# A change to a kernel

A Trainium2 kernel in Tile. Each change is traced through the code before it is run; then its result is given, and at the end why.

## The inputs

From the reference program:

~~~python
kernel_name = 'mk_adaln_d1_jaxref_r4_69b49a'
~~~

The reference program's inputs, by name, type and shape:

~~~text
L0_attn_out: float32 [4, 2048, 256]
L0_attn_Ww: float32 [256, 256]
L0_attn_Wr: float32 [256, 256]
L0_attn_decay: float32 [4]
L0_attn_log_alpha: float32 [4]
L0_ffn_w1_w: float32 [1024, 256]
L0_ffn_w1_s: float32 [1024]
L0_ffn_w2_w: float32 [1024, 256]
L0_ffn_w2_s: float32 [1024]
L0_ffn_h1_w: float32 [1024, 1024]
L0_ffn_h1_s: float32 [1024]
L0_ffn_h2_w: float32 [1024, 1024]
L0_ffn_h2_s: float32 [1024]
L0_ffn_w3_w: float32 [256, 1024]
L0_ffn_w3_s: float32 [256]
L0_c: float32 [4, 256]
L0_wmod: float32 [256, 1536]
~~~

## The kernel

This version passes the check below. Parts that the changes do not touch are left out, as marked.

~~~python
from contextlib import ExitStack, contextmanager
import numpy as np
import concourse.bass as bass
import concourse.tile as tile
from concourse import mybir
from concourse._compat import with_exitstack
F32 = mybir.dt.float32
FR = mybir.dt.float32r
BF = mybir.dt.bfloat16
U16 = mybir.dt.uint16
I32 = mybir.dt.int32
AF = mybir.ActivationFunctionType
ALU = mybir.AluOpType
AX = mybir.AxisListType
PSUM = bass.MemoryType.PSUM
DRAM = bass.MemoryType.DRAM
P = 128
C = 64
K = 32
IDENT = 0
KEPT = 128
DIFF, STRICT, PROW, TAIL = (KEPT + n for n in (0, 64, 128, 192))
NCONST = KEPT + 193
# ... lines 24 to 34 left out
def over(ap, dim, n):
    shape = list(ap.shape)
    shape.insert(dim, n)
    return ap.unsqueeze(dim).to_broadcast(shape)
class Engine:
    def __init__(self, eng):
        self.eng, self.last = eng, None
    def __getattr__(self, name):
        make = getattr(self.eng, name)
        def call(*args, **kwargs):
            made = make(*args, **kwargs)
            self.last = made.ins
            return made
        return call
@with_exitstack
def adaln_block_kernel(ctx: ExitStack, tc: tile.TileContext, x_in, ww, wr, decay, log_alpha, w1, w2, h1, h2, w3, scol,
                       s3, c_t, wmod, consts, out):
    nc = tc.nc
    B, T, D = x_in.shape
    H = decay.shape[0]
    HID = w1.shape[1]
    NK, NH = D // P, HID // P
    NS = T // C
    NP = NS // 2
    N = 2 * B * C
    EPS = 1e-5
    pe, dve, act, pool, sp = (Engine(e) for e in (nc.tensor, nc.vector, nc.scalar, nc.gpsimd, nc.sync))
    engines = (pe, dve, act, pool, sp)
    @contextmanager
    def stage():
        with ExitStack() as stack:
            for e in engines:
                if e.last is not None:
                    stack.enter_context(tc.issue_after(e.last))
            yield
    cp = ctx.enter_context(tc.tile_pool(name="const", bufs=1))
    ps2 = ctx.enter_context(tc.tile_pool(name="ps2", bufs=2, space=PSUM))
    ps1 = ctx.enter_context(tc.tile_pool(name="ps1", bufs=1, space=PSUM))
    pf = ctx.enter_context(tc.tile_pool(name="pf", bufs=3, space=PSUM))
    dp = ctx.enter_context(tc.tile_pool(name="dram", bufs=1, space=DRAM))
    kept = cp.tile([P, KEPT], F32, name="kept")
    ident = kept[:, IDENT:IDENT + P]
    wwT = cp.tile([P, NK, D], F32, name="wwT")
    wrT = cp.tile([P, 2, NK, D], F32, name="wrT")
    sc = cp.tile([P, 4, NH], F32, name="sc")
    LT = cp.tile([P, 4, C], F32, name="LT")
    NLT = cp.tile([P, 4, C], F32, name="NLT")
    gpT = cp.tile([P, 2, C], F32, name="gpT")
    gtail = cp.tile([P, H], F32, name="gtail")
    gC = cp.tile([P, 2], F32, name="gC")
    mod = cp.tile([P, 4, 2, D], F32, name="mod")
    modT = cp.tile([P, 4, B], F32, name="modT")
    half = cp.tile([P, 8], F32, name="half")
    SA, CA, GA, GB = range(4)
    fw1 = cp.tile([P, NK, HID], FR, name="fw1")
    fw2 = cp.tile([P, NK, HID], FR, name="fw2")
    fw3 = cp.tile([P, NH, D], FR, name="fw3")
    flag = cp.tile([1, 1], I32, name="flag")
    ys = [cp.tile([P, 2, D], F32, name=f"y{n}") for n in range(6)]
    rks = [cp.tile([P, 2, D], F32, name=f"rk{n}") for n in range(2)]
    keys = [cp.tile([P, 2, 2, 2, C + 1], F32, name=f"keys{n}") for n in range(2)]
    vs = [cp.tile([P, 2, D], F32, name=f"v{n}") for n in range(2)]
    rkgs = [cp.tile([P, 2, 2, 2, C], F32, name=f"rkg{n}") for n in range(2)]
    xns = [t.rearrange("q p n b t -> q (p n b t)").rearrange("q (n d) -> q n d", n=2) for t in rkgs]
    wkgs = [cp.tile([P, 2, D], F32, name=f"wkg{n}") for n in range(2)]
    hid = cp.tile([P, 2, D], F32, name="hid")
    IT = cp.tile([P, 2, 8, C], F32, name="IT")
    E = cp.tile([P, 2, 8, C], F32, name="E")
    S = cp.tile([P, 2, 4, C], F32, name="S")
    U = cp.tile([P, K, K], F32, name="U")
    Z = cp.tile([P, 16, K], F32, name="Z")
    Dm = cp.tile([P, 2, 8, K], F32, name="Dm")
    d1 = dp.tile([4, 2, 8, K, K], F32, name="d1")
    d2 = dp.tile([K, 4, 2, 8, K], F32, name="d2")
    fhs = [dp.tile([NH, P, NH, P], F32, name=f"fh{n}") for n in range(2)]
# ... lines 110 to 113 left out
    ap = ctx.enter_context(tc.tile_pool(name="att", bufs=1))
    st = ctx.enter_context(tc.tile_pool(name="stats", bufs=2))
    def move(out, in_):
        sp.dma_start(out=out, in_=in_)
    def heads(t):
        return t.rearrange("q n (a d) -> q (n a) d", d=C)
    def load(s):
        for b in range(2):
            move(out=ys[s % 6][C * b:C * b + C], in_=x_in[b::2, s * C:(s + 1) * C, :].rearrange("q t d -> t q d"))
    def moments(x):
        mv = st.tile([P, 2, 2], F32, tag="mv", name="mv")
        for n in range(2):
            bs = st.tile([P, 6], F32, tag="bs", name="bs")
            dve.bn_stats(bs, x[:, n, :])
            dve.bn_aggr(mv[:, n, :], bs)
        rs = st.tile([P, 2], F32, tag="rs", name="rs")
# ... lines 130 to 132 left out
    def local_hidden(s, hid):
        x = ys[s % 6]
        mv, rs = moments(x)
        for n in range(2):
            dve.scalar_tensor_tensor(hid[:, n, :], x[:, n, :], mv[:, n, 0:1], mod[:, CA, n, :], ALU.subtract, ALU.mult)
        for n in range(2):
            dve.scalar_tensor_tensor(hid[:, n, :], hid[:, n, :], rs[:, n:n + 1], mod[:, SA, n, :], ALU.mult, ALU.add)
        sq = ap.tile([P, 2, D], F32, tag="sq", name="sq")
        act.activation(sq, hid, AF.Square)
        return sq
    def local_sizes(sq):
        rn = st.tile([P, 8], F32, tag="rn", name="rn")
        dve.tensor_reduce(rn, heads(sq), AX.X, ALU.add)
        dve.tensor_scalar(rn, rn, 1e-24, None, ALU.max)
        pool.tensor_tensor(rn, rn, half, ALU.pow)
        return rn
    def local_units(s, hid, rn):
        pool.tensor_tensor(heads(rks[s % 2]), heads(hid), over(rn, 2, C), ALU.mult)
    def local_residual(s, hid):
        x = ys[s % 6]
        t = ap.tile([P, 2, D], F32, tag="tmp", name="gh")
        pool.tensor_tensor(t, hid, mod[:, GA], ALU.mult)
        pool.tensor_tensor(x, x, t, ALU.add)
    def local_keys(s, hid):
        key, rk = keys[s % 2], rks[s % 2]
        tp = ps2.tile([P, 2, 2, 2, P], F32, tag="a2", name="tp")
        for a, src in enumerate((hid, rk)):
            for p in range(2):
                for n in range(2):
                    pe.transpose(tp[:, a, p, n, :], src[:, n, p * P:(p + 1) * P], ident)
        hT = ap.tile([P, 2, 2, P], F32, tag="hT", name="hT")
        act.copy(hT[:, :, 0, :], tp[:, 0, :, 0, :])
        act.copy(hT[:, :, 1, :].rearrange("q p (b t) -> q p b t", t=C)[:, :, ::-1, :],
                 tp[:, 0, :, 1, :].rearrange("q p (b t) -> q p b t", t=C))
        k4, old = (t.rearrange("q p n b t -> q (p n b) t") for t in (key, keys[1 - s % 2]))
        if s > 0:
            dve.tensor_copy(k4[:, :, 0:1], old[:, :, C:C + 1])
        act.copy(k4[:, :, 1:C + 1], tp[:, 1].rearrange("q p n (b t) -> q (p n b) t", t=C))
        return hT
    def local_reads(s):
        pool.tensor_tensor(rkgs[s % 2].rearrange("q p n b t -> q p (n b) t"),
                           keys[s % 2].rearrange("q p n b t -> q p (n b) t")[:, :, :, 1:C + 1], over(gpT, 2, 4), ALU.mult)
    def local_shift(s):
        rk, wkg = rks[s % 2], wkgs[s % 2]
        for b in range(2):
            if s > 0:
                move(out=wkg[C * b:C * b + 1], in_=rks[1 - s % 2][C * b + C - 1:C * b + C])
            move(out=wkg[C * b + 1:C * b + C], in_=rk[C * b:C * b + C - 1])
    def local_writes(s):
        w4 = wkgs[s % 2].rearrange("q n (a d) -> q n a d", d=C)
        pool.tensor_tensor(w4, w4, over(over(gtail, 1, 2), 3, C), ALU.mult)
    def local_values(s, hT):
        vp = ps1.tile([P, 2, D], F32, tag="a1", name="vp")
        for n in range(2):
            for k in range(NK):
                pe.matmul(vp[:, n, :], lhsT=hT[:, k, n, :], rhs=wwT[:, k, :], start=k == 0, stop=k == NK - 1)
        act.copy(vs[s % 2], vp)
    def local_grams():
        Gs = []
        for i in range(2):
            G = ps2.tile([P, 2, 2, 256], F32, tag="a2", name="G")
# ... lines 194 to 201 left out
        def masked(to, i, at, by):
            g4 = Gs[i].rearrange("q h p m -> q (h p) m")[:, :, 0:2 * (C + 1)].rearrange("q a (n t) -> q a n t", t=C + 1)
            dve.tensor_tensor(to[:, i].rearrange("q (a n) t -> q a n t", n=2), g4[:, :, :, at:at + C], over(by, 2, 2),
                              ALU.mult)
# ... lines 206 to 220 left out
    def local_inverse(j):
        n, w = j // 2 + 1, K - 1 - j
        t = ap.tile([P, 16, K], F32, tag="zt", name="zt")
# ... lines 224 to 226 left out
    def local_blocks():
        dst = d2.rearrange("(c g) x s u i -> g (x s u) c i", g=2)
        for g in range(2):
            move(out=dst[g], in_=Z[C * g:C * g + C])
        E4 = E.rearrange("q s (a n) i -> q (s a) n i", n=2)
        for b in range(2):
            for k in range(2):
                for n in range(2):
                    r = slice(C * (b ^ n) + K * k, C * (b ^ n) + K * k + K)
                    move(out=E4[r, :, n, K * k:K * k + K],
                         in_=d2[:, 2 * b + k].rearrange("j s (a n) i -> j (s a) n i", n=2)[:, :, n, :])
    def local_diagonal():
        E4, D4 = (t.rearrange("q s (a n) i -> q (s a) n i", n=2) for t in (E, Dm))
        dve.transpose(D4[:, :, 0, :], E4[:, :, 0, 0:K])
        for b in range(2):
            dve.transpose(D4[C * b:C * b + K, :, 1, :], E4[C * (1 - b):C * (1 - b) + K, :, 1, 0:K])
    def local_merge1():
        yp = ps2.tile([P, 2, 512], F32, tag="a2", name="yp")
        for i in range(2):
            for u in range(8):
                for b in range(2):
                    a, e, n, m = C * b, C * (b ^ u % 2), u % 2, (4 * i + u // 2) * K
                    pe.matmul(yp[e + K:e + C, n, m:m + K], lhsT=E[a:a + K, i, u, K:C], rhs=Dm[a:a + K, i, u, :],
                              start=True, stop=True)
        Y = ap.tile([P, 2, 8, K], F32, tag="Y", name="Y")
        for b in range(2):
            r = slice(C * b + K, C * b + C)
            act.copy(Y.rearrange("q s (a n) i -> q n (s a) i", n=2)[r],
                     yp[r, :, 0:8 * K].rearrange("q n (a i) -> q n a i", i=K))
        return Y
    def local_merge2(Y):
        ep = ps1.tile([P, 2, 8, K], F32, tag="a1", name="ep")
        for i in range(2):
            for u in range(8):
                for b in range(2):
                    a = C * b
                    pe.matmul(ep[a:a + K, i, u, :], lhsT=Y[a + K:a + C, i, u, :], rhs=E[a + K:a + C, i, u, K:C],
                              start=True, stop=True)
        for b in range(2):
            r = slice(C * b, C * b + K)
            act.copy(E[r, :, :, K:C], ep[r])
    UNITS = [(p, n, h, b) for p in range(2) for n in range(2) for h in range(2) for b in range(2)]
    BY_NH = [(p, n, h, b) for p in range(2) for b in range(2) for n in range(2) for h in range(2)]
    BY_NB = [(p, n, h, b) for p in range(2) for h in range(2) for n in range(2) for b in (1, 0)]
    def at(p, h):
        return slice(P * p + C * h, P * p + C * h + C)
    def rec_state(s):
        key, rkg, v = keys[s % 2], rkgs[s % 2], vs[s % 2]
        R = ps2.tile([P, 2, 512], F32, tag="a2", name="R")
        O = ps2.tile([P, 2, 512], F32, tag="a2", name="O")
        for p, n, h, b in UNITS:
            r, m = slice(C * h, C * h + C), (2 * n + p) * C
            e = C * (b ^ n)
            pe.matmul(R[e:e + C, h, m:m + C], lhsT=key[r, p, n, b, 0:C], rhs=S[r, b, 2 * p + n, :], start=True, stop=True)
        for p, n, h, b in BY_NH:
            r, o, m = slice(C * h, C * h + C), C * (h ^ n), (2 * p + b) * C
            pe.matmul(O[o:o + C, n, m:m + C], lhsT=S[r, b, 2 * p + n, :], rhs=rkg[r, p, n, b, :], start=True, stop=True)
        by = "q n (p h e) -> q h (n p) e"
        dve.tensor_tensor(v.rearrange(by, p=2, h=2), v.rearrange(by, p=2, h=2),
                          R[:, :, 0:256].rearrange("q h (m e) -> q h m e", e=C), ALU.subtract)
        oT = ap.tile([P, 4, 2, C], F32, tag="oT", name="oT")
        act.copy(oT.rearrange("q (p n) b t -> q n p (b t)", n=2), O[:, :, 0:256].rearrange("q n (p c) -> q n p c", p=2))
        return oT
    def rec_values(s):
        v = vs[s % 2]
        V = ps2.tile([P, 2, 512], F32, tag="a2", name="V")
        for p, n, h, b in BY_NB:
            q, e, u = slice(C * b, C * b + C), C * (b ^ n), 4 * h + 2 * p + n
            pe.matmul(V[q, n, at(p, h)], lhsT=E[e:e + C, s % 2, u, :], rhs=v[e:e + C, n, at(p, h)], start=True, stop=True)
        vn = ap.tile([P, 2, D], F32, tag="vn", name="vn")
        act.copy(vn, V[:, :, 0:D])
        return vn
    def rec_update(s, vn, oT):
        wkg = wkgs[s % 2]
        new = ps2.tile([P, 2, 2, 256], F32, tag="a2", name="new")
        OI, SS = new[:, :, 0, :], new[:, :, 1, :]
        for p, n, h, b in UNITS:
            q, m = slice(C * b, C * b + C), (2 * p + n) * C
            pe.matmul(SS[C * h:C * h + C, b, m:m + C], lhsT=wkg[q, n, at(p, h)], rhs=vn[q, n, at(p, h)],
                      start=True, stop=True)
        for p, n, h, b in UNITS:
            q, o, u, m = slice(C * b, C * b + C), C * (h ^ n), 4 * h + 2 * p + n, (2 * p + n) * C
            pe.matmul(OI[o:o + C, b, m:m + C], lhsT=vn[q, n, at(p, h)], rhs=IT[q, s % 2, u, :], start=True, stop=True)
        for p in range(2):
            m = slice(2 * p, 2 * p + 2)
            dve.scalar_tensor_tensor(S[:, :, m, :].rearrange("q b m e -> q b (m e)"),
                                     S[:, :, m, :].rearrange("q b m e -> q b (m e)"), gC[:, p:p + 1],
                                     SS[:, :, p * P:(p + 1) * P], ALU.mult, ALU.add)
        new4 = OI.rearrange("q b (m t) -> q m b t", t=C)
        if oT is None:
            oT = ap.tile([P, 4, 2, C], F32, tag="oT", name="oT")
            dve.tensor_copy(oT, new4)
        else:
            dve.tensor_tensor(oT, new4, oT, ALU.add)
        return oT
    def rec_out(s, oT):
        y = ys[s % 6]
        ap_ = ps1.tile([P, 2, D], F32, tag="a1", name="ap_")
        for n in range(2):
            for p in range(2):
                pe.matmul(ap_[:, n, :], lhsT=oT[:, 2 * p + n].rearrange("q b t -> q (b t)"), rhs=wrT[:, n, p, :],
                          start=p == 0, stop=p == 1)
        t = ap.tile([P, 2, D], F32, tag="tmp", name="ga")
        dve.tensor_tensor(t, ap_, mod[:, GA], ALU.mult)
        pool.tensor_tensor(y, y, t, ALU.add)
    def split(to, a, eng=None):
        act.copy(to[0], a)
        (eng or dve).tensor_tensor(to[1], a, to[0].bitcast(F32), ALU.subtract)
    def ffn_norm(s, xn=None):
        y = ys[s % 6]
        mv, rs = moments(y)
        xn = ap.tile([P, 2, D], F32, tag="xn", name="xn") if xn is None else xn
        for n in range(2):
            dve.tensor_scalar(xn[:, n, :], y[:, n, :], mv[:, n, 0:1], rs[:, n:n + 1], ALU.subtract, ALU.mult)
        return xn
    def ffn_turn(s, xn, hs, exact):
        tp = ps1.tile([P, NK, 2, P], F32, tag="a1", name="tpf")
        for k in range(NK):
            for n in range(2):
                pe.transpose(tp[:, k, n, :], xn[:, n, k * P:(k + 1) * P], ident)
        half_ = slice(s % 2 * B * C, (s % 2 + 1) * B * C)
        hm = ap.tile([P, NK, B * C], F32, tag="hm", name="hm") if exact else hs[:, :, 0, half_]
        for k in range(NK):
            for b in range(B):
                act.activation(hm[:, k, C * b:C * b + C], tp[:, k, b // 2, C * (b % 2):C * (b % 2) + C],
                               AF.Identity, bias=modT[:, k, b:b + 1], scale=modT[:, 2 + k, b:b + 1])
        if exact:
            split([hs[:, :, 0, half_], hs[:, :, 1, half_]], hm)
    class Ffn:
        GATED, GELU, LAST = 16, 64, 8
        UNITS = GATED + GELU + LAST
        def __init__(self, g, hs, fp, exact):
            self.g, self.a, self.fp, self.exact = g, hs, fp, exact
            self.parts = 2 if exact else 1
            self.next, self.new = None, {}
        def run(self):
            for o in range(NH):
                yield from self.gated(o)
            for layer in range(2):
                for o in range(NH):
                    yield from self.hidden(layer, o)
            for i in range(2):
                for n in range(2):
                    yield from self.last(i, n)
        def ring(self, k):
            return self.fp.tile([P, k, P], FR if self.exact else F32, tag="w", name="w", bufs=3)
        def fetch(self, src, o):
            t = self.ring(src.shape[0] // P)
            move(out=t, in_=src[:, o:o + P].rearrange("(k p) o -> p k o", p=P))
            return t
        def acts(self, o):
            if o == 0:
                self.next = self.fp.tile([P, NH, self.parts, N], FR if self.exact else F32, tag="act", name="act")
            to = self.next[:, o, 0, :]
            if self.exact:
                to = self.fp.tile([P, N], F32, tag="raw", name="raw", bufs=3)
            return to
        def done(self, o, to, eng=None):
            if self.exact:
                split([self.next[:, o, 0, :], self.next[:, o, 1, :]], to, eng)
            if o == NH - 1:
                self.a = self.next
        def product(self, ps, w, units):
            count = w.shape[1] * self.parts
            for m in range(count):
                k, i = divmod(m, self.parts)
                pe.matmul(ps, lhsT=w[:, k, :], rhs=self.a[:, k, i, :], start=m == 0, stop=m == count - 1)
                if (m + 1) * units % count == 0 and m < count - 1:
                    yield
        def gated(self, o):
            pair = []
            for w, src in ((fw1, w1), (fw2, w2)):
                ps = pf.tile([P, N], F32, tag="f", name="ps1")
                w = w[:, :, o * P:o * P + P] if self.exact else self.fetch(src, o * P)
                yield from self.product(ps, w, 1)
                pair.append(ps)
                if len(pair) == 1:
                    sg = self.fp.tile([P, N], F32, tag="sg", name="sg", bufs=2)
                    act.activation(sg, ps, AF.Silu, scale=sc[:, 0, o:o + 1])
                    yield
            to = self.acts(o)
            dve.scalar_tensor_tensor(to, pair[1], sc[:, 1, o:o + 1], sg, ALU.mult, ALU.mult)
            self.done(o, to, pool)
            yield
        def hidden(self, layer, o):
            ps = pf.tile([P, N], F32, tag="f", name="ps2")
            if self.exact:
                w = self.ring(NH)
                move(out=w.bitcast(F32), in_=fhs[layer][o])
            else:
                w = self.fetch((h1, h2)[layer], o * P)
            yield from self.product(ps, w, 4)
            to = self.acts(o)
            act.activation(to, ps, AF.Gelu, scale=sc[:, 2 + layer, o:o + 1])
            self.done(o, to)
            yield
        def last(self, i, n):
            if n == 0:
                self.ps = pf.tile([P, 2, D], F32, tag="f", name="ps3")
            at_ = slice((2 * i + n) * P, (2 * i + n + 1) * P)
            for d in (0,) if self.exact else range(0, D, P):
                w = fw3 if self.exact else self.fetch(w3, d)
                count = NH * self.parts
                for m in range(count):
                    k, j = divmod(m, self.parts)
                    pe.matmul(self.ps[:, n, d:d + w.shape[2]], lhsT=self.a[:, k, j, at_], rhs=w[:, k, :],
                              start=m == 0, stop=m == count - 1)
                    if d == 0 and m == count // 2 - 1:
                        yield
            end = self.g == NP - 1 and i == 1
            if n == 1 or end:
                m = slice(n, n + 1) if end else slice(0, 2)
                t = ap.tile([P, 2, D], F32, tag="gb", name="gb")
                dve.tensor_tensor(t[:, m], self.ps[:, m], mod[:, GB, m], ALU.mult)
                self.new[i] = t, m
                if end or self.g == NP - 1:
                    self.store(i, dve)
            yield
        def store(self, i, eng):
            (t, m), s = self.new[i], 2 * self.g + i
            y = ys[s % 6]
            eng.tensor_tensor(y[:, m], y[:, m], t[:, m], ALU.add)
            for b in range(2):
                rows = out[b::2, s * C:(s + 1) * C, :].rearrange("q t d -> t q d")
                move(out=rows[:, m], in_=y[C * b:C * b + C, m])
    with tc.tile_pool(name="setup", bufs=1) as su:
        cT = su.tile([P, NK, B], F32, name="cT")
        move(out=cT, in_=c_t.rearrange("(k p) b -> p k b", p=P))
        wmv = wmod.rearrange("(k p) o -> p k o", p=P)
        wm = [su.tile([P, NK, 2 * D], F32, name=f"wm{n}") for n in range(3)]
        move(out=wm[0], in_=wmv[:, :, 0:2 * D])
        load(0)
        dec = su.tile([P, 2, H], F32, name="dec")
        move(out=dec[:, 0, :], in_=decay.partition_broadcast(P))
        sk = su.tile([P, NCONST - KEPT], F32, name="sk")
        move(out=sk, in_=consts[:, KEPT:NCONST])
        load(1)
        move(out=kept, in_=consts[:, 0:KEPT])
        for j in (1, 2):
            move(out=wm[j], in_=wmv[:, :, 2 * j * D:2 * (j + 1) * D])
        move(out=wwT, in_=ww.rearrange("(k p) o -> p k o", p=P))
        fws = [dp.tile(list(w.shape), F32, name=f"fw{n}") for n, w in enumerate((w1, w2, w3))]
        parts = [(t, k) for t in (fw1, fw2) for k in range(NK)] + [(fw3, k) for k in range(0, NH, 4)]
        layers = [(n, k) for n in range(2) for k in range(NH)]
        staged = []
        def copy_layer(n, k, eng):
            eng.dma_start(out=fhs[n][:, :, k, :],
                          in_=(h1, h2)[n].rearrange("(k p) (o c) -> k o p c", p=P, c=P)[k])
        def fetch(m):
            t = su.tile([P, HID], F32, tag="st", name="st", bufs=12)
            staged.append(t)
            n, k = layers[m]
            act.dma_start(out=t, in_=(h1, h2)[n][P * k:P * k + P, :])
        bad = pf.tile([1, 512], F32, tag="f", name="bad")
        ones = su.tile([P, 1], BF, name="ones")
        dve.memset(ones, 1.0)
        count = len(parts) + len(layers)
        def inspect(n):
            if n < len(parts):
                t, k = parts[n]
                src = t[:, k:k + 1024 // t.shape[2], :].bitcast(U16).rearrange("q k o -> q (k o)")
            else:
                src = staged[n - len(parts)].bitcast(U16)
            low = su.tile([P, 1024], BF, tag="low", name="low", bufs=3)
            act.copy(low, src.rearrange("q (o e) -> q o e", e=2)[:, :, 0])
            for m in range(2):
                pe.matmul(bad, lhsT=ones, rhs=low[:, 512 * m:512 * m + 512], start=n == 0 and m == 0,
                          stop=n == count - 1 and m == 1)
        scT = su.tile([P, NK, B], F32, name="scT")
        act.activation(scT, cT, AF.Silu)
        with stage():
            for to, of in zip(fws, (w1, w2, w3)):
                act.dma_start(out=to, in_=of)
            for m in range(5):
                fetch(m)
        with stage():
            gam = su.tile([P, H], F32, name="gam")
            act.activation(gam, dec[:, 0, :], AF.Sigmoid)
            lg = su.tile([P, H], F32, name="lg")
            act.activation(lg, gam, AF.Ln)
        for to, of in ((fw1, fws[0]), (fw2, fws[1]), (fw3, fws[2])):
            move(out=to.bitcast(F32), in_=of.rearrange("(k p) o -> p k o", p=P))
        move(out=dec[:, 1, :], in_=log_alpha.partition_broadcast(P))
        move(out=wrT[:, 0], in_=wr.rearrange("(k p) o -> p k o", p=P))
        for h in range(2):
            move(out=wrT[C * (1 - h):C * (1 - h) + C, 1], in_=wr.rearrange("(k h p) o -> h p k o", h=2, p=C)[h])
        s3b = su.tile([P, D], F32, name="s3b")
        move(out=s3b, in_=s3.partition_broadcast(P))
        move(out=sc, in_=scol)
        def part(at_, n):
            return sk[:, at_ - KEPT:at_ - KEPT + n]
        scb = su.tile([P, NK, B, C], F32, name="scb")
        dve.tensor_copy(scb, over(scT, 3, C))
        def rows(n, k):
            return scb[:, k, 2 * n:2 * n + 2, :].rearrange("q b t -> q (b t)")
        for n in range(2):
            ps = pf.tile([P, 2, D], F32, tag="f", name="ps_mod")
# ... lines 524 to 527 left out
        lgc = su.tile([P, 2], F32, name="lgc")
        for h in range(2):
            r = slice(C * h, C * h + C)
            dve.tensor_copy(lgc[r, :], lg[r, :].rearrange("q (p h) -> q h p", h=2)[:, h, :])
        with stage():
            for p in range(2):
                for h in range(2):
                    head = 2 * p + h
                    act.activation(LT[:, 2 * h + p, :], part(DIFF, C), AF.Exp, scale=lg[:, head:head + 1])
            act.activation(gtail, lg, AF.Exp, scale=part(TAIL, 1))
            for p in range(2):
                act.activation(gpT[:, p, :], part(PROW, C), AF.Exp, scale=lgc[:, p:p + 1])
            act.activation(gC, lgc, AF.Exp, scale=float(C))
        h0, h1_ = (su.tile([P, 2, D], F32, name=f"hid{n}") for n in range(2))
        rn = local_sizes(local_hidden(0, h0))
        local_units(0, h0, rn)
        with stage():
            dve.tensor_tensor(LT, LT, over(part(STRICT, C), 1, 4), ALU.mult)
            dve.tensor_scalar(NLT, LT, -1.0, None, ALU.mult)
            rn = local_sizes(local_hidden(1, h1_))
            local_units(1, h1_, rn)
            for m in range(5, 9):
                fetch(m)
        with stage():
            inspect(0)
            inspect(1)
        with stage():
            hT = local_keys(0, h0)
            local_values(0, hT)
            local_shift(0)
        with stage():
            hT = local_keys(1, h1_)
            local_grams()
        with stage():
            local_values(1, hT)
            local_reads(1)
            local_shift(1)
            local_writes(0)
            local_writes(1)
            for m in range(9, 12):
                fetch(m)
            load(2)
            load(3)
        alc = su.tile([P, 2, 2], F32, name="alc")
        with stage():
            for h in range(2):
                r = slice(C * h, C * h + C)
                for n in range(2):
                    dve.tensor_copy(alc[r, n, :], dec[r, 1, :].rearrange("q (p h) -> q h p", h=2)[:, h ^ n, :])
            act.activation(alc, alc, AF.Exp)
            for j, to in ((2, GA), (5, GB)):
                for n in range(2):
                    ps = pf.tile([P, 2, D], F32, tag="f", name="ps_mod")
# ... lines 581 to 583 left out
                    raw = su.tile([P, D], F32, tag="raw", name="raw", bufs=4)
                    act.copy(raw, ps[:, 0, :])
                    ab = su.tile([P, D], F32, tag="size", name="size", bufs=2)
# ... lines 587 to 590 left out
            psT = ps1.tile([P, 512], F32, tag="a1", name="ps_modT")
            for n in range(4):
                for k in range(NK):
                    at_ = 3 * D + n * P
                    pe.matmul(psT[:, n * B:n * B + B], lhsT=wm[at_ // (2 * D)][:, k, at_ % (2 * D):at_ % (2 * D) + P],
                              rhs=scT[:, k, :], start=k == 0, stop=k == NK - 1)
        with stage():
            for j in range(K - 1):
                local_inverse(j)
            local_residual(0, h0)
            local_residual(1, h1_)
        with stage():
            local_blocks()
            for n in range(2, count):
                with stage():
                    inspect(n)
                    if 12 <= 12 + n - len(parts) < len(layers):
                        fetch(12 + n - len(parts))
                    elif 12 < n < 21:
                        copy_layer(0, n - 13, act)
        with stage():
            rn = local_sizes(local_hidden(2, h0))
            local_units(2, h0, rn)
            rn = local_sizes(local_hidden(3, h1_))
            dve.tensor_tensor(mod[:, GB], mod[:, GB], over(s3b, 1, 2), ALU.mult)
            dve.tensor_copy(modT[:, 0:2, :], psT[:, 0:2 * B])
            dve.tensor_scalar(modT[:, 2:4, :], psT[:, 2 * B:4 * B], 1.0, None, ALU.add)
            for p in range(2):
                for n in range(2):
                    dve.tensor_scalar(wrT[:, n, p, :], wrT[:, n, p, :], alc[:, n, p:p + 1], None, ALU.mult)
            local_residual(2, h0)
        with stage():
            local_diagonal()
            Y = local_merge1()
            hT = local_keys(2, h0)
        with stage():
            local_merge2(Y)
        with stage():
            vn = rec_values(0)
            local_values(2, hT)
        with stage():
            oT0 = rec_update(0, vn, None)
            local_shift(2)
            local_units(3, h1_, rn)
        with stage():
            oT1 = rec_state(1)
            rec_out(0, oT0)
        with stage():
            vn = rec_values(1)
            hT = local_keys(3, h1_)
        with stage():
            oT = rec_update(1, vn, oT1)
            local_values(3, hT)
            local_writes(2)
            local_shift(3)
        with stage():
            rec_out(1, oT)
            ffn_norm(0, xns[0])
            local_grams()
        with stage():
            ffn_norm(1, xns[1])
            local_residual(3, h1_)
            local_writes(3)
        some = su.tile([1, 1], F32, name="some")
        dve.tensor_reduce(some, bad, AX.X, ALU.add)
        dve.tensor_scalar(flag, some, 0.0, None, ALU.is_gt)
    val = nc.values_load(flag, min_val=0, max_val=1)
    NU = Ffn.UNITS
    def planned(exact, hs, fp):
        plan, had = {}, {"hs": hs}
        def add(u, what, *args, to=None):
            def do():
                got = what(*(had[a[1:]] if isinstance(a, str) else a for a in args))
                if to:
                    had[to] = got
            plan.setdefault(u, []).append(do)
        def turned(s):
            if s % 2 == 0:
                had["hs"] = new_hs(fp, exact)
            ffn_turn(s, had["xn"], had["hs"], exact)
        merge = None
        for g in range(1, NP):
            a, b = 2 * g, 2 * g + 1
            if g == 1:
                rows_, start = 1, 2
            else:
                u = max(merge + 9, NU * (g - 2) + 10)
                add(max(NU * (g - 2) + 2, 0), load, a)
                add(max(NU * (g - 2) + 18, 0), load, b)
                for s, v in ((a, u), (b, u + 13)):
                    add(v, local_hidden, s, hid, to="sq")
                    add(v + 3, local_sizes, "=sq", to="rn")
                    add(v + 4, local_units, s, hid, "=rn")
                    add(v + 7, local_shift, s)
                    add(v + 8, local_keys, s, hid, to="hT")
                    add(v + 9, local_residual, s, hid)
                    add(v + 11, local_values, s, "=hT")
                    add(v + 11, local_reads, s)
                    add(v + 12, local_writes, s)
                u = max(u + 24, merge + 28)
                add(u, local_grams)
                rows_, start = 1, u + 11
            for j in range(K - 1):
                add(start + j // rows_, local_inverse, j)
            u = start + (K - 2) // rows_ + 1
            add(u, local_blocks)
            merge = max(u + 11, NU * (g - 1) - 4)
            m = merge
            add(m - 4, rec_state, a, to="oT")
            add(m - 1, local_diagonal)
            add(m, local_merge1, to="Y")
            add(m + 3, local_merge2, "=Y")
            for s, v in ((a, m + 6), (b, m + 16)):
                if s == b:
                    add(m + 13, rec_state, b, to="oT")
                add(v, rec_values, s, to="vn")
                add(v + 3, rec_update, s, "=vn", "=oT", to="oT")
                add(v + 6, rec_out, s, "=oT")
                add(v + 10, ffn_norm, s, to="xn")
                add(v + 14, turned, s)
        return plan, had
    def new_hs(fp, exact):
        return fp.tile([P, NK, 2 if exact else 1, N], FR if exact else F32, tag="hs", name="hs", bufs=1)
    def steps(exact):
        for e in engines:
            e.last = None
        with tc.tile_pool(name="ffn", bufs=2) as fp:
            hs = new_hs(fp, exact)
            with stage():
                ffn_turn(0, xns[0], hs, exact)
                ffn_turn(1, xns[1], hs, exact)
            with stage():
                local_reads(2)
                local_reads(3)
            plan, had = planned(exact, hs, fp)
            if exact:
                for k in range(NH):
                    plan.setdefault(k, []).append(lambda k=k: copy_layer(1, k, sp))
            u, f = 0, None
            for g in range(NP):
                before, f = f, Ffn(g, had["hs"], fp, exact)
                for n, _ in enumerate(f.run()):
                    if before and n == 17:
                        with stage():
                            before.store(1, pool)
                    if g < NP - 1 and n == NU - 2:
                        with stage():
                            f.store(0, pool)
                    for what in plan.pop(u, ()):
                        with stage():
                            what()
                    u += 1
            assert not plan, plan
    with tc.If(val == 0) as cmp:
        steps(True)
    with cmp.Else():
        steps(False)
def kernel(**inputs):
    import concourse.bacc as _bacc
# ... lines 750 to 761 left out
    for name, a in given.items():
        a = np.ascontiguousarray(a)
        arrays[f"in_{name}_dram"] = a
        args.append(nc.dram_tensor(f"in_{name}_dram", a.shape, mybir.dt.from_np(a.dtype), kind="ExternalInput").ap())
    shape = g["L0_attn_out"].shape
    args.append(nc.dram_tensor("out_0_dram", shape, F32, kind="ExternalOutput").ap())
# ... lines 768 to 772 left out
~~~

## The check

Each version is built for the chip and then run in the instruction-level simulator with its race detector on. The run must end, and the outputs must be finite and agree with the reference within bounds. A version can fail by a data race, a semaphore race, a deadlock, NaN or inf, wrong values, a read of memory that it has not written, or a refusal by the build. The simulator fills memory that was never written with NaN and refuses most reads of bytes that still belong to an earlier tile. Tile gives a tile its slot at its first write; tiles of one tag take their slots in the order in which the code first writes them, while other ready work may be reordered; a deadlock over slots is found when the kernel is built.

## Change 1, to the kernel above

~~~diff
--- before.py
+++ after.py
@@ -95,7 +95,7 @@
     keys = [cp.tile([P, 2, 2, 2, C + 1], F32, name=f"keys{n}") for n in range(2)]
     vs = [cp.tile([P, 2, D], F32, name=f"v{n}") for n in range(2)]
     rkgs = [cp.tile([P, 2, 2, 2, C], F32, name=f"rkg{n}") for n in range(2)]
-    xns = [t.rearrange("q p n b t -> q (p n b t)").rearrange("q (n d) -> q n d", n=2) for t in rkgs]
+    xn0 = rkgs[0].rearrange("q p n b t -> q (p n b t)").rearrange("q (n d) -> q n d", n=2)
     wkgs = [cp.tile([P, 2, D], F32, name=f"wkg{n}") for n in range(2)]
     hid = cp.tile([P, 2, D], F32, name="hid")
     IT = cp.tile([P, 2, 8, C], F32, name="IT")
@@ -355,17 +355,19 @@
     class Ffn:
         GATED, GELU, LAST = 16, 64, 8
         UNITS = GATED + GELU + LAST
-        def __init__(self, g, hs, fp, exact):
-            self.g, self.a, self.fp, self.exact = g, hs, fp, exact
+        def __init__(self, g, i, hs, fp, exact):
+            self.steps, self.fp, self.exact = range(2 * g, 2 * g + 2) if i is None else (2 * g + i,), fp, exact
+            self.n = len(self.steps) * B * C
+            self.a = hs if i is None else hs[:, :, :, i * B * C:(i + 1) * B * C]
             self.parts = 2 if exact else 1
-            self.next, self.new = None, {}
+            self.next, self.new = None, []
         def run(self):
             for o in range(NH):
                 yield from self.gated(o)
             for layer in range(2):
                 for o in range(NH):
                     yield from self.hidden(layer, o)
-            for i in range(2):
+            for i in range(len(self.steps)):
                 for n in range(2):
                     yield from self.last(i, n)
         def ring(self, k):
@@ -376,10 +378,10 @@
             return t
         def acts(self, o):
             if o == 0:
-                self.next = self.fp.tile([P, NH, self.parts, N], FR if self.exact else F32, tag="act", name="act")
+                self.next = self.fp.tile([P, NH, self.parts, self.n], FR if self.exact else F32, tag="act", name="act")
             to = self.next[:, o, 0, :]
             if self.exact:
-                to = self.fp.tile([P, N], F32, tag="raw", name="raw", bufs=3)
+                to = self.fp.tile([P, self.n], F32, tag="raw", name="raw", bufs=3)
             return to
         def done(self, o, to, eng=None):
             if self.exact:
@@ -396,20 +398,20 @@
         def gated(self, o):
             pair = []
             for w, src in ((fw1, w1), (fw2, w2)):
-                ps = pf.tile([P, N], F32, tag="f", name="ps1")
+                ps = pf.tile([P, self.n], F32, tag="f", name="ps1")
                 w = w[:, :, o * P:o * P + P] if self.exact else self.fetch(src, o * P)
                 yield from self.product(ps, w, 1)
                 pair.append(ps)
                 if len(pair) == 1:
-                    sg = self.fp.tile([P, N], F32, tag="sg", name="sg", bufs=2)
+                    sg = self.fp.tile([P, self.n], F32, tag="sg", name="sg", bufs=2)
                     act.activation(sg, ps, AF.Silu, scale=sc[:, 0, o:o + 1])
                     yield
             to = self.acts(o)
             dve.scalar_tensor_tensor(to, pair[1], sc[:, 1, o:o + 1], sg, ALU.mult, ALU.mult)
-            self.done(o, to, pool)
+            self.done(o, to, pool if o < NH - 2 else dve)
             yield
         def hidden(self, layer, o):
-            ps = pf.tile([P, N], F32, tag="f", name="ps2")
+            ps = pf.tile([P, self.n], F32, tag="f", name="ps2")
             if self.exact:
                 w = self.ring(NH)
                 move(out=w.bitcast(F32), in_=fhs[layer][o])
@@ -433,17 +435,17 @@
                               start=m == 0, stop=m == count - 1)
                     if d == 0 and m == count // 2 - 1:
                         yield
-            end = self.g == NP - 1 and i == 1
+            end = self.steps[i] == NS - 1
             if n == 1 or end:
                 m = slice(n, n + 1) if end else slice(0, 2)
                 t = ap.tile([P, 2, D], F32, tag="gb", name="gb")
                 dve.tensor_tensor(t[:, m], self.ps[:, m], mod[:, GB, m], ALU.mult)
-                self.new[i] = t, m
-                if end or self.g == NP - 1:
-                    self.store(i, dve)
+                self.new.append((self.steps[i], t, m))
+                if end or self.steps[i] == NS - 2:
+                    self.store(dve)
             yield
-        def store(self, i, eng):
-            (t, m), s = self.new[i], 2 * self.g + i
+        def store(self, eng):
+            s, t, m = self.new.pop(0)
             y = ys[s % 6]
             eng.tensor_tensor(y[:, m], y[:, m], t[:, m], ALU.add)
             for b in range(2):
@@ -465,47 +467,42 @@
         for j in (1, 2):
             move(out=wm[j], in_=wmv[:, :, 2 * j * D:2 * (j + 1) * D])
         move(out=wwT, in_=ww.rearrange("(k p) o -> p k o", p=P))
-        fws = [dp.tile(list(w.shape), F32, name=f"fw{n}") for n, w in enumerate((w1, w2, w3))]
-        parts = [(t, k) for t in (fw1, fw2) for k in range(NK)] + [(fw3, k) for k in range(0, NH, 4)]
-        layers = [(n, k) for n in range(2) for k in range(NH)]
+        parts = [(t, w, k) for t, w in ((fw1, w1), (fw2, w2)) for k in range(NK)]
+        parts += [(fw3, w3, k) for k in range(0, NH, 4)] + [(fhs[n], w, k) for n, w in enumerate((h1, h2)) for k in range(NH)]
         staged = []
-        def copy_layer(n, k, eng):
-            eng.dma_start(out=fhs[n][:, :, k, :],
-                          in_=(h1, h2)[n].rearrange("(k p) (o c) -> k o p c", p=P, c=P)[k])
-        def fetch(m):
+        def fetch():
             t = su.tile([P, HID], F32, tag="st", name="st", bufs=12)
+            _, w, k = parts[len(staged)]
             staged.append(t)
-            n, k = layers[m]
-            act.dma_start(out=t, in_=(h1, h2)[n][P * k:P * k + P, :])
+            k2 = HID // w.shape[1]
+            act.dma_start(out=t.rearrange("q (k o) -> q k o", k=k2),
+                          in_=w[P * k:P * (k + k2), :].rearrange("(k p) o -> p k o", p=P))
         bad = pf.tile([1, 512], F32, tag="f", name="bad")
         ones = su.tile([P, 1], BF, name="ones")
         dve.memset(ones, 1.0)
-        count = len(parts) + len(layers)
         def inspect(n):
-            if n < len(parts):
-                t, k = parts[n]
-                src = t[:, k:k + 1024 // t.shape[2], :].bitcast(U16).rearrange("q k o -> q (k o)")
-            else:
-                src = staged[n - len(parts)].bitcast(U16)
-            low = su.tile([P, 1024], BF, tag="low", name="low", bufs=3)
-            act.copy(low, src.rearrange("q (o e) -> q o e", e=2)[:, :, 0])
+            to, w, k = parts[n]
+            low = su.tile([P, HID], BF, tag="low", name="low", bufs=3)
+            act.copy(low, staged[n].bitcast(U16).rearrange("q (o e) -> q o e", e=2)[:, :, 0])
             for m in range(2):
                 pe.matmul(bad, lhsT=ones, rhs=low[:, 512 * m:512 * m + 512], start=n == 0 and m == 0,
-                          stop=n == count - 1 and m == 1)
+                          stop=n == len(parts) - 1 and m == 1)
+            if w is h1 or w is h2:
+                act.dma_start(out=to[:, :, k, :].rearrange("o p c -> p o c"),
+                              in_=staged[n].rearrange("q (o c) -> q o c", c=P))
+            else:
+                k2 = HID // w.shape[1]
+                dve.tensor_copy(to[:, k:k + k2, :].rearrange("q k o -> q (k o)"), staged[n])
         scT = su.tile([P, NK, B], F32, name="scT")
         act.activation(scT, cT, AF.Silu)
         with stage():
-            for to, of in zip(fws, (w1, w2, w3)):
-                act.dma_start(out=to, in_=of)
-            for m in range(5):
-                fetch(m)
+            for m in range(6):
+                fetch()
         with stage():
             gam = su.tile([P, H], F32, name="gam")
             act.activation(gam, dec[:, 0, :], AF.Sigmoid)
             lg = su.tile([P, H], F32, name="lg")
             act.activation(lg, gam, AF.Ln)
-        for to, of in ((fw1, fws[0]), (fw2, fws[1]), (fw3, fws[2])):
-            move(out=to.bitcast(F32), in_=of.rearrange("(k p) o -> p k o", p=P))
         move(out=dec[:, 1, :], in_=log_alpha.partition_broadcast(P))
         move(out=wrT[:, 0], in_=wr.rearrange("(k p) o -> p k o", p=P))
         for h in range(2):
@@ -546,8 +543,8 @@
             dve.tensor_scalar(NLT, LT, -1.0, None, ALU.mult)
             rn = local_sizes(local_hidden(1, h1_))
             local_units(1, h1_, rn)
-            for m in range(5, 9):
-                fetch(m)
+            for m in range(3):
+                fetch()
         with stage():
             inspect(0)
             inspect(1)
@@ -564,8 +561,8 @@
             local_shift(1)
             local_writes(0)
             local_writes(1)
-            for m in range(9, 12):
-                fetch(m)
+            for m in range(3):
+                fetch()
             load(2)
             load(3)
         alc = su.tile([P, 2, 2], F32, name="alc")
@@ -601,61 +598,39 @@
             local_residual(1, h1_)
         with stage():
             local_blocks()
-            for n in range(2, count):
+            for n in range(2, len(parts)):
                 with stage():
                     inspect(n)
-                    if 12 <= 12 + n - len(parts) < len(layers):
-                        fetch(12 + n - len(parts))
-                    elif 12 < n < 21:
-                        copy_layer(0, n - 13, act)
-        with stage():
-            rn = local_sizes(local_hidden(2, h0))
-            local_units(2, h0, rn)
-            rn = local_sizes(local_hidden(3, h1_))
+                    if n > 2 and len(staged) < len(parts):
+                        fetch()
+        with stage():
+            rn = local_sizes(local_hidden(2, hid))
+            local_units(2, hid, rn)
             dve.tensor_tensor(mod[:, GB], mod[:, GB], over(s3b, 1, 2), ALU.mult)
             dve.tensor_copy(modT[:, 0:2, :], psT[:, 0:2 * B])
             dve.tensor_scalar(modT[:, 2:4, :], psT[:, 2 * B:4 * B], 1.0, None, ALU.add)
             for p in range(2):
                 for n in range(2):
                     dve.tensor_scalar(wrT[:, n, p, :], wrT[:, n, p, :], alc[:, n, p:p + 1], None, ALU.mult)
-            local_residual(2, h0)
+            local_residual(2, hid)
         with stage():
             local_diagonal()
             Y = local_merge1()
-            hT = local_keys(2, h0)
         with stage():
             local_merge2(Y)
         with stage():
             vn = rec_values(0)
-            local_values(2, hT)
-        with stage():
-            oT0 = rec_update(0, vn, None)
-            local_shift(2)
-            local_units(3, h1_, rn)
-        with stage():
-            oT1 = rec_state(1)
-            rec_out(0, oT0)
-        with stage():
-            vn = rec_values(1)
-            hT = local_keys(3, h1_)
-        with stage():
-            oT = rec_update(1, vn, oT1)
-            local_values(3, hT)
-            local_writes(2)
-            local_shift(3)
-        with stage():
-            rec_out(1, oT)
-            ffn_norm(0, xns[0])
-            local_grams()
-        with stage():
-            ffn_norm(1, xns[1])
-            local_residual(3, h1_)
-            local_writes(3)
+        with stage():
+            oT = rec_update(0, vn, None)
+        with stage():
+            rec_out(0, oT)
+            ffn_norm(0, xn0)
         some = su.tile([1, 1], F32, name="some")
         dve.tensor_reduce(some, bad, AX.X, ALU.add)
         dve.tensor_scalar(flag, some, 0.0, None, ALU.is_gt)
     val = nc.values_load(flag, min_val=0, max_val=1)
     NU = Ffn.UNITS
+    FIRST = 2 * NU - Ffn.LAST
     def planned(exact, hs, fp):
         plan, had = {}, {"hs": hs}
         def add(u, what, *args, to=None):
@@ -668,46 +643,55 @@
             if s % 2 == 0:
                 had["hs"] = new_hs(fp, exact)
             ffn_turn(s, had["xn"], had["hs"], exact)
-        merge = None
+        def later(u, n):
+            for _ in range(n):
+                u += 2 if u < FIRST else 1
+            return u
+        def recur(s, u):
+            add(u, rec_values, s, to="vn")
+            add(later(u, 3), rec_update, s, "=vn", "=oT", to="oT")
+            add(later(u, 6), rec_out, s, "=oT")
+            add(later(u, 10), ffn_norm, s, to="xn")
+            add(later(u, 13), turned, s)
+        def local(s, u, new=True):
+            if new:
+                add(u, local_hidden, s, hid, to="sq")
+                add(later(u, 3), local_sizes, "=sq", to="rn")
+                add(later(u, 4), local_units, s, hid, "=rn")
+                add(later(u, 9), local_residual, s, hid)
+            add(later(u, 7), local_shift, s)
+            add(later(u, 8), local_keys, s, hid, to="hT")
+            add(later(u, 11), local_values, s, "=hT")
+            add(later(u, 11), local_reads, s)
+            add(later(u, 12), local_writes, s)
+        add(0, rec_state, 1, to="oT")
+        recur(1, 8)
+        local(2, -12, False)
+        u = 4
         for g in range(1, NP):
             a, b = 2 * g, 2 * g + 1
-            if g == 1:
-                rows_, start = 1, 2
-            else:
-                u = max(merge + 9, NU * (g - 2) + 10)
-                add(max(NU * (g - 2) + 2, 0), load, a)
-                add(max(NU * (g - 2) + 18, 0), load, b)
-                for s, v in ((a, u), (b, u + 13)):
-                    add(v, local_hidden, s, hid, to="sq")
-                    add(v + 3, local_sizes, "=sq", to="rn")
-                    add(v + 4, local_units, s, hid, "=rn")
-                    add(v + 7, local_shift, s)
-                    add(v + 8, local_keys, s, hid, to="hT")
-                    add(v + 9, local_residual, s, hid)
-                    add(v + 11, local_values, s, "=hT")
-                    add(v + 11, local_reads, s)
-                    add(v + 12, local_writes, s)
-                u = max(u + 24, merge + 28)
-                add(u, local_grams)
-                rows_, start = 1, u + 11
+            if g > 1:
+                u = later(merge, 6)
+                add(max(u - 18, 0), load, a)
+                add(max(u - 4, 0), load, b)
+                local(a, u)
+                u = later(u, 11)
+            local(b, u)
+            add(later(u, 12), local_grams)
+            u = later(u, 21)
             for j in range(K - 1):
-                add(start + j // rows_, local_inverse, j)
-            u = start + (K - 2) // rows_ + 1
+                add(later(u, j * 2 // 3), local_inverse, j)
+            u = later(u, (K - 2) * 2 // 3 + 1)
             add(u, local_blocks)
-            merge = max(u + 11, NU * (g - 1) - 4)
+            merge = max(later(u, 11), FIRST + NU * (g - 2) + 10)
             m = merge
             add(m - 4, rec_state, a, to="oT")
             add(m - 1, local_diagonal)
             add(m, local_merge1, to="Y")
-            add(m + 3, local_merge2, "=Y")
-            for s, v in ((a, m + 6), (b, m + 16)):
-                if s == b:
-                    add(m + 13, rec_state, b, to="oT")
-                add(v, rec_values, s, to="vn")
-                add(v + 3, rec_update, s, "=vn", "=oT", to="oT")
-                add(v + 6, rec_out, s, "=oT")
-                add(v + 10, ffn_norm, s, to="xn")
-                add(v + 14, turned, s)
+            add(later(m, 3), local_merge2, "=Y")
+            recur(a, later(m, 6))
+            add(later(m, 12), rec_state, b, to="oT")
+            recur(b, later(m, 16))
         return plan, had
     def new_hs(fp, exact):
         return fp.tile([P, NK, 2 if exact else 1, N], FR if exact else F32, tag="hs", name="hs", bufs=1)
@@ -717,25 +701,18 @@
         with tc.tile_pool(name="ffn", bufs=2) as fp:
             hs = new_hs(fp, exact)
             with stage():
-                ffn_turn(0, xns[0], hs, exact)
-                ffn_turn(1, xns[1], hs, exact)
-            with stage():
-                local_reads(2)
-                local_reads(3)
+                ffn_turn(0, xn0, hs, exact)
             plan, had = planned(exact, hs, fp)
-            if exact:
-                for k in range(NH):
-                    plan.setdefault(k, []).append(lambda k=k: copy_layer(1, k, sp))
             u, f = 0, None
-            for g in range(NP):
-                before, f = f, Ffn(g, had["hs"], fp, exact)
+            for g, i in [(0, 0), (0, 1)] + [(g, None) for g in range(1, NP)]:
+                before, f = f, Ffn(g, i, had["hs"], fp, exact)
                 for n, _ in enumerate(f.run()):
                     if before and n == 17:
                         with stage():
-                            before.store(1, pool)
-                    if g < NP - 1 and n == NU - 2:
+                            before.store(pool)
+                    if i is None and g < NP - 1 and n == NU - 2:
                         with stage():
-                            f.store(0, pool)
+                            f.store(pool)
                     for what in plan.pop(u, ()):
                         with stage():
                             what()
~~~

### Trace

1. Hunks in order.
 - `xns` becomes `xn0`, a view of `rkgs[0]` only.
 - `Ffn` takes `(g, i, ...)`. Width `self.n` is 256 or 512, and `self.a` is `hs` or a slice of it. Tiles under tags `act`, `raw`, `sg` and `f` take that width. The last two gated columns split on `dve`.
 - `last` and `store` use a FIFO list `self.new`.
 - Setup: the DRAM copies `fws` and `copy_layer` go. All 22 weight pieces pass through `st` (12 slots), and `inspect` then writes `fw1/fw2/fw3` by `dve.tensor_copy` or `fhs` by an `act` DMA.
 - Chunk 2 uses `hid` instead of `h0`. Chunks 1 and 3 move from setup to the plan.
 - The plan is rebuilt with `later`, `recur`, `local` and `FIRST`.
 - `steps` turns only chunk 0 beforehand and runs passes (0,0), (0,1), (1,None) and so on.

2. Sizes. `modT[:, 0:2, :]` beside `modT[:, 2 + k, ...]` gives NK = 2, so D = 256. `GATED` = 16 is two units per column, so NH = 8 and HID = 1024. B = 4 because `b // 2` serves two pairs of batches, and N = 512 is one PSUM bank of fp32. The constants' values are left out, but nothing below rests on them.

3. Weight pieces. `parts` has 2 + 2 + 2 + 16 = 22 entries. For `w3`, k2 = 1024/256 = 4, so rows 128k to 128(k+4) fill `[P, 4, 256]`, which matches `to[:, k:k + k2, :]`. For `h1` k2 = 1. Destination `fhs[n][:, :, k, :]` as "p o c" receives columns (o c) of row block k, and `fhs[layer][o]` is then read as [p, k, c], the same layout as before. `w is h1` compares the argument itself, because the setup tile is called `h1_`. The layout holds.

4. Can the `st` ring starve? Fetches number 6 + 3 + 3 = 12 before the loop. The loop's first fetch, at n = 3, makes piece 12 and needs piece 0's slot. Piece 0 is read by `act.copy` and `dve.tensor_copy` in `inspect(0)`, both earlier in the code. Piece 12 is used at n = 12, and the last, piece 21, is fetched at n = 12 and used at n = 21. No cycle appears. The `tensor_copy` runs SBUF to SBUF on the Vector engine and a float32r output is what `split` already writes through `act.copy`, so the operands are ordinary.

5. Setup recurrence. `rec_update(0, vn, None)` writes a fresh `oT`, `rec_out(0, oT)` reads it, and `ffn_norm(0, xn0)` writes `rkgs[0]`. Only `local_reads(1)` ran in setup, and it writes `rkgs[1]`, so chunk 1's values survive for `rec_state(1)`.

6. Plan order for chunks 1, 2 and 3 below `FIRST` = 2·88 − 8 = 168, where `later` adds 2 per step.
 - Chunk 1: `rec_state` 0, `rec_values` 8, `rec_update` 14, `rec_out` 20, `ffn_norm` 28, `turned` 8 + 26 = 34.
 - Chunk 2: `local(2, -12, False)` gives shift 2, keys 4, values and reads 10, writes 12.
 - Chunk 3: `local(3, 4)` gives hidden 4, sizes 10, units 12, shift 18, keys 20, residual 22, values and reads 26, writes 28. Grams come at 28.
 Does `local_hidden(3, hid)` at 4 destroy `hid` before `local_keys(2, hid)` at 4? The keys call was added first, so it is traced first. `rks[1]` is read by shift 2 at unit 2, before units(3) at 12. `wkgs[1]` is read at 14 and rewritten at 18. `vs[1]` is read at 8 and rewritten at 26. `keys[1]` is read at 0 and rewritten at 20. `IT` is read at 14, before grams at 28. `xn0` is read by `ffn_turn(0)` before `local_reads(2)` at 10. All of these are safe in code order.

7. Unit counts. Gated: `product(..., 1)` has count 4 (2 when not exact), and `(m + 1) * 1 % count == 0` only at the excluded last m, so there is no yield inside. Each column yields twice: 16. Hidden yields 3 + 1 per column: 64. `last` yields twice per call, and a half pass makes two calls: 4. Half passes are 84 units each: (0,0) covers u = 0 to 83, (0,1) covers 84 to 167, and pass 1 has its first yield at u = 168. Half pass (0,1) reads `hs` half 1 from 84, and `turned(1)` is at 34, so that deadline is met.

8. Is chunk 3 turned before pass 1 reads it? For g = 1: `u = later(4, 21)` = 46. Inverses run at `later(46, j * 2 // 3)`, from 46 through 66 for j = 15 to 86 for j = 30. `later(46, 30 * 2 // 3 + 1)` = 46 + 42 = 88 for `local_blocks`. `merge = max(later(88, 11), 168 - 88 + 10)` = max(110, 90) = 110. Chunk 2: `recur(2, later(110, 6))` = 122, update 128, out 134, norm 142, turned 122 + 26 = 148. `rec_state(3)` is at 134, traced after `rec_out(2)` at the same unit, so `oT` is intact. Chunk 3: `recur(3, later(110, 16))` = 142, update 148, out 154, norm 162, and `add(later(u, 13), turned, s)` = 142 + 26 = 168.

9. What runs first at u = 168? The driver is `for n, _ in enumerate(f.run()):` with `plan.pop(u, ())` inside the body, so the body for 168 follows pass 1's first yield. Before that yield, `gated(0)` runs `yield from self.product(ps, w, 1)` without any yield of its own, then the Silu. Those matmuls read `rhs=self.a[:, k, i, :]`, all 512 columns, with `self.a = hs` since `i is None`. The tile is the one made by `new_hs` at `turned(2)`, unit 148, where `ffn_turn(2)` wrote only `half_` = 0:256. Columns 256:512 are written by `ffn_turn(3)`, traced after these matmuls. No dependency can put a later-traced write ahead of an earlier-traced read; it becomes a write that waits for the read.

10. What do those bytes hold? Tag `hs` has `bufs=1`, so the new tile takes the slot of the first `hs`. Columns 256:512 hold chunk 1's activations written through the earlier tile, not written through the new one. The read is of bytes still belonging to an earlier tile, which the simulator refuses. Both branches share the plan, so either value of `flag` meets it.

11. Does the same slip recur? For g = 2, the second bound of `merge` is 178, and the first: u = later(110, 6) = 122, then 144, grams at 168, `later(144, 21)` = 177, blocks at 198, merge 209. `turned(5)` falls at 209 + 29 = 238, below 256. Only g = 1 is late.

12. Stores. (0,0) leaves one entry, popped at n = 17 of (0,1); (0,1)'s is popped at n = 17 of pass 1. In pass 1 the entry of i = 0 is appended at unit 83 and popped at 86, and that of i = 1 in the next pass. `ys[0]` is stored at 84 + 17 = 101, long before chunk 6 loads. The FIFO closes.

13. Weighing. Weights, rings and stores hold. The certain fault is `turned(3)` one unit after its first reader, independent of schedule. Ahead of it in execution nothing fails. Forecast: the first gated product of pass 1 reads the second half of the new `hs` before it is written.

Verdict before the run: it reads memory that it has not written, or goes out of bounds (chance of passing: 6 in 100).

### Result

The version read memory that it had not written, or went out of bounds.

~~~text
RuntimeError: Attempt to read data for sbuf tensor hs_2484 (id: 347) accessed memory that's potentially conflicting with
  - hs_848 (line 697, id: 176)
~~~

## Trying a fix

Steps 8 to 10 found it: `hs_2484`, from unit 148, is read over bytes still owned by `hs_848`, allocated at line 697. `turned(3)` must precede unit 168. Similarly, if `NS` reaches 12, `load(11)` at 356 precedes the store of `ys[5]` at 361; both deadlines are mended.

~~~diff
--- before.py
+++ after.py
@@ -653,5 +653,5 @@
             add(later(u, 6), rec_out, s, "=oT")
             add(later(u, 10), ffn_norm, s, to="xn")
-            add(later(u, 13), turned, s)
+            add(later(u, 12), turned, s)
         def local(s, u, new=True):
             if new:
@@ -674,5 +674,5 @@
                 u = later(merge, 6)
                 add(max(u - 18, 0), load, a)
-                add(max(u - 4, 0), load, b)
+                add(u + 2, load, b)
                 local(a, u)
                 u = later(u, 11)
~~~

`turned(3)` lands at 142 + 24 = 166, after its norm at 162 and before pass 1 reads. `turned(2)` at 146 still follows the old `hs` tile's last reads near 100. `load(b)` now falls at u + 2, after the pending store and before `local_hidden` at u + 11 or later. The remaining risk is a fault in setup or the interleaved plan that the refused read hid; the traced buffer orders make that unlikely. Chance of passing: 85 in 100.

The patched version passed the check.

The run confirms that with both hunks the check passes; the patched version was not run on a chip. Moving `turned` to `later(u, 12)` cures the fault. It shortens the spacing after `ffn_norm` for every recurrence in the plan. By the count of units, packing `local_inverse` tighter for g = 1 would also serve. No run tested the `load` hunk alone; it matters only if `NS` reaches 12, and it delays the prefetch by six units.

## Why change 1 failed

The deciding rule, that most reads of bytes an earlier tile owns are refused, is the stated check. The starting kernel had `turned(3)` at 44 + 16 + 14 = 74, before pass 1 at 88, and loaded `b` at `NU * (g - 2) + 18`, one unit after the store that frees the buffer. A chip (not run) would be harmed: by the code the first product of pass 1, with the first column of `fw1`, multiplies chunk 1's activations for chunk 3.

The trace in hindsight. The forecast was right. Steps 7 to 10 decided it, and the recount agrees. Step 1 says too broadly that tiles under tag `f` take the width `self.n`: only `ps1` and `ps2` do, while `ps3`, `ps_mod` and `bad` keep their shapes. It is also false in "Chunks 1 and 3 move from setup to the plan": `local_keys(1, h1_)`, `local_values(1, hT)` and the rest of chunk 1's local work stay in setup, only its recurrence moves, and chunk 2's keys, values and shift move too; step 6 has this right. Step 11's "Only g = 1 is late" was tested for g = 2 only, but holds: `turned(7)` falls at 279 + 29 = 308 against 344, and for later groups the first bound in `merge` is the previous `merge` plus 70 and the second grows by 88, so `merge` grows no faster than the passes. Step 12 checked the buffer reuse for `ys[0]` only and so passed over `load(11)`, which overtakes a store if `NS` reaches 12; the runs do not show whether it does. The patched version moves both deadlines. No deciding step rested on left-out lines.

To carry over. When a software schedule is restretched by hand, recompute the unit of the last producer for each consumer pass, and of each reload against the last store of its buffer; remember that a generator's code before its first yield runs before that unit's planned work.
